# ScalarE schedule of the attention stage: the attention copies of one chunk are spread between the phasor and inverse steps of later work

A Trainium2 kernel in raw Bass, reviewed for correctness before it was run.

## The reference

~~~python
import numpy as np
import jax
import jax.numpy as jnp
def _softmax(x, axis=-1):
    return jax.nn.softmax(x, axis=axis)
def _gelu(x):
    return jax.nn.gelu(x, approximate=True)
def _silu(x):
    return jax.nn.silu(x)
def _sigmoid(x):
    return jax.nn.sigmoid(x)
def _layernorm(x, axis=-1, eps=1e-05):
    m = jnp.mean(x, axis=axis, keepdims=True)
    v = jnp.var(x, axis=axis, keepdims=True)
    return (x - m) / jnp.sqrt(v + eps)
def _scatter_add(tgt, idx, src, axis=0):
    return tgt.at[idx].add(src)
def _segment_sum(src, seg, n):
    return jax.ops.segment_sum(src, seg, n)
kernel_name = 'mk_vit_tower_postln_d1_tok_img1024_r4_55f55a'
def setup_inputs(seed: int=0):
    np.random.seed(seed)
    _w = jnp.asarray
    def _rec_inputs():
        import jax
        import jax.numpy as jnp
        _rk = jax.random.key(seed)
        x = -0.00016672 + 0.999947 * jax.random.normal(jax.random.fold_in(_rk, 1), (64, 3, 96, 96), jnp.float32)
        return x
    x = _rec_inputs()
    def _L0_tok_setup():
        import jax, jax.numpy as jnp
        import numpy as np
        IMG = 96
        PATCH = 16
        C_IN = 3
        EMBED = 256
        NPH = IMG // PATCH
        NUM_PATCHES = NPH * NPH
        PATCH_DIM = PATCH * PATCH * C_IN
        key = jax.random.key(seed)
        k_x, k_w, k_b, k_cls, k_pos = jax.random.split(key, 5)
        x = jax.random.normal(k_x, (64, C_IN, IMG, IMG), dtype=jnp.float32)
        W = jax.random.normal(k_w, (EMBED, PATCH_DIM), dtype=jnp.float32) * (1.0 / np.sqrt(PATCH_DIM))
        b = jax.random.normal(k_b, (EMBED,), dtype=jnp.float32) * 0.01
        cls_token = jax.random.normal(k_cls, (1, 1, EMBED), dtype=jnp.float32) * 0.02
        pos_embed = jax.random.normal(k_pos, (1, NUM_PATCHES + 1, EMBED), dtype=jnp.float32) * 0.02
        return {'x': x, 'W': W, 'b': b, 'cls_token': cls_token, 'pos_embed': pos_embed}
    _L0_tok_all = _L0_tok_setup()
    _L0_tok_in = {k: v for k, v in _L0_tok_all.items() if k in ('W', 'b', 'cls_token', 'pos_embed')}
    del _L0_tok_all
    def _L0_attn_setup():
        import jax, jax.numpy as jnp
        import numpy as np
        DIM = 256
        HEADS = 8
        DIM_HEAD = 64
        DIM_INNER = HEADS * DIM_HEAD
        FRAC_GRAD = 0.5
        SCALE = DIM_HEAD ** (-0.5)
        def _forward(x, gamma, W_qkv, b_qkv, W_a, b_a, W_out, b_out):
            b, n, d = x.shape
            norm = jnp.clip(jnp.linalg.norm(x, axis=-1, keepdims=True), 1e-12)
            xn = x / norm * d ** 0.5 * gamma
            qkv = xn @ W_qkv + b_qkv
            qkv = qkv.reshape(b, n, 3, HEADS, DIM_HEAD)
            qkv = jnp.transpose(qkv, (2, 0, 3, 1, 4))
            q, k, v = (qkv[0], qkv[1], qkv[2])
            q = q * SCALE
            a = xn @ W_a + b_a
            a = a * FRAC_GRAD + jax.lax.stop_gradient(a) * (1.0 - FRAC_GRAD)
            a = a.reshape(b, n, HEADS, DIM_HEAD, 2)
            a = jnp.transpose(a, (0, 2, 1, 3, 4))
            re, im = (a[..., 0], a[..., 1])
            mag = jnp.sqrt(re * re + im * im)
            theta = jnp.arctan2(im, re)
            cum_log_r = jnp.cumsum(jax.nn.log_sigmoid(mag), axis=2)
            cum_theta = jnp.cumsum(theta, axis=2)
            a_cum_real = jnp.exp(cum_log_r) * jnp.cos(cum_theta)
            a_cum_real_inv = 1.0 / jnp.clip(a_cum_real, 1e-10)
            q = q * a_cum_real
            k = k * a_cum_real_inv
            sim = jnp.einsum('bhid,bhjd->bhij', q, k)
            causal_mask = jnp.triu(jnp.ones((n, n), dtype=bool), 1)
            attn = jnp.where(causal_mask, jnp.zeros((), sim.dtype), sim)
            out = jnp.einsum('bhij,bhjd->bhid', attn, v)
            out = jnp.transpose(out, (0, 2, 1, 3)).reshape(b, n, DIM_INNER)
            return out @ W_out + b_out
        key = jax.random.key(seed)
        ks = jax.random.split(key, 8)
        b, n = (1, 1024)
        x = jax.random.normal(ks[0], (b, n, DIM), dtype=jnp.float32)
        gamma = jnp.ones((DIM,), dtype=jnp.float32)
        W_qkv = jax.random.normal(ks[1], (DIM, DIM_INNER * 3), dtype=jnp.float32) * 0.02
        b_qkv = jnp.zeros((DIM_INNER * 3,), dtype=jnp.float32)
        W_a = jax.random.normal(ks[2], (DIM, DIM_INNER * 2), dtype=jnp.float32) * 0.02
        b_a = jnp.zeros((DIM_INNER * 2,), dtype=jnp.float32)
        W_out = jax.random.normal(ks[3], (DIM_INNER, DIM), dtype=jnp.float32) * 0.02
        b_out = jnp.zeros((DIM,), dtype=jnp.float32)
        return {'x': x, 'gamma': gamma, 'W_qkv': W_qkv, 'b_qkv': b_qkv, 'W_a': W_a, 'b_a': b_a, 'W_out': W_out, 'b_out': b_out}
    _L0_attn_all = _L0_attn_setup()
    _L0_attn_in = {k: v for k, v in _L0_attn_all.items() if k in ('gamma', 'W_qkv', 'b_qkv', 'W_a', 'b_a', 'W_out', 'b_out')}
    del _L0_attn_all
    def _L0_ffn_setup():
        import jax, jax.numpy as jnp
        import numpy as np
        T, Z, D_DIM = (8, 512, 256)
        N_EXP, P_SLOT, H = (64, 32, 256)
        LN_EPS = 1e-05
        key = jax.random.key(seed)
        k = jax.random.split(key, 5)
        s = 0.02
        return {'x': jax.random.normal(k[0], (T, Z, D_DIM), dtype=jnp.float32), 'phi_w': jax.random.normal(k[1], (N_EXP * P_SLOT, D_DIM), dtype=jnp.float32) * s, 'phi_b': jax.random.normal(k[2], (N_EXP * P_SLOT,), dtype=jnp.float32) * s, 'expert_w': jax.random.normal(k[3], (N_EXP, D_DIM, H), dtype=jnp.float32) * s, 'expert_b': jax.random.normal(k[4], (N_EXP, H), dtype=jnp.float32) * s}
    _L0_ffn_all = _L0_ffn_setup()
    _L0_ffn_in = {k: v for k, v in _L0_ffn_all.items() if k in ('phi_w', 'phi_b', 'expert_w', 'expert_b')}
    del _L0_ffn_all
    return {'x': x, 'L0_tok_W': _L0_tok_in['W'], 'L0_tok_b': _L0_tok_in['b'], 'L0_tok_cls_token': _L0_tok_in['cls_token'], 'L0_tok_pos_embed': _L0_tok_in['pos_embed'], 'L0_attn_gamma': _L0_attn_in['gamma'], 'L0_attn_W_qkv': _L0_attn_in['W_qkv'], 'L0_attn_b_qkv': _L0_attn_in['b_qkv'], 'L0_attn_W_a': _L0_attn_in['W_a'], 'L0_attn_b_a': _L0_attn_in['b_a'], 'L0_attn_W_out': _L0_attn_in['W_out'], 'L0_attn_b_out': _L0_attn_in['b_out'], 'L0_ffn_phi_w': _L0_ffn_in['phi_w'], 'L0_ffn_phi_b': _L0_ffn_in['phi_b'], 'L0_ffn_expert_w': _L0_ffn_in['expert_w'], 'L0_ffn_expert_b': _L0_ffn_in['expert_b']}
def reference(x, L0_tok_W, L0_tok_b, L0_tok_cls_token, L0_tok_pos_embed, L0_attn_gamma, L0_attn_W_qkv, L0_attn_b_qkv, L0_attn_W_a, L0_attn_b_a, L0_attn_W_out, L0_attn_b_out, L0_ffn_phi_w, L0_ffn_phi_b, L0_ffn_expert_w, L0_ffn_expert_b):
    import jax
    import jax.numpy as jnp
    def _L0_tok_ref(x, W, b, cls_token, pos_embed):
        import jax, jax.numpy as jnp
        import numpy as np
        IMG = 96
        PATCH = 16
        C_IN = 3
        EMBED = 256
        NPH = IMG // PATCH
        NUM_PATCHES = NPH * NPH
        PATCH_DIM = PATCH * PATCH * C_IN
        B, C, H, Wd = x.shape
        nph, npw = (H // PATCH, Wd // PATCH)
        patches = x.reshape(B, C, nph, PATCH, npw, PATCH)
        patches = patches.transpose(0, 2, 4, 1, 3, 5)
        patches = patches.reshape(B, nph * npw, C * PATCH * PATCH)
        proj = jnp.einsum('bnd,ed->bne', patches, W) + b
        cls = jnp.broadcast_to(cls_token, (B, 1, cls_token.shape[-1]))
        out = jnp.concatenate([cls, proj], axis=1) + pos_embed
        return out
    def _L0_attn_ref(x, gamma, W_qkv, b_qkv, W_a, b_a, W_out, b_out):
        import jax, jax.numpy as jnp
        import numpy as np
        DIM = 256
        HEADS = 8
        DIM_HEAD = 64
        DIM_INNER = HEADS * DIM_HEAD
        FRAC_GRAD = 0.5
        SCALE = DIM_HEAD ** (-0.5)
        def _forward(x, gamma, W_qkv, b_qkv, W_a, b_a, W_out, b_out):
            b, n, d = x.shape
            norm = jnp.clip(jnp.linalg.norm(x, axis=-1, keepdims=True), 1e-12)
            xn = x / norm * d ** 0.5 * gamma
            qkv = xn @ W_qkv + b_qkv
            qkv = qkv.reshape(b, n, 3, HEADS, DIM_HEAD)
            qkv = jnp.transpose(qkv, (2, 0, 3, 1, 4))
            q, k, v = (qkv[0], qkv[1], qkv[2])
            q = q * SCALE
            a = xn @ W_a + b_a
            a = a * FRAC_GRAD + jax.lax.stop_gradient(a) * (1.0 - FRAC_GRAD)
            a = a.reshape(b, n, HEADS, DIM_HEAD, 2)
            a = jnp.transpose(a, (0, 2, 1, 3, 4))
            re, im = (a[..., 0], a[..., 1])
            mag = jnp.sqrt(re * re + im * im)
            theta = jnp.arctan2(im, re)
            cum_log_r = jnp.cumsum(jax.nn.log_sigmoid(mag), axis=2)
            cum_theta = jnp.cumsum(theta, axis=2)
            a_cum_real = jnp.exp(cum_log_r) * jnp.cos(cum_theta)
            a_cum_real_inv = 1.0 / jnp.clip(a_cum_real, 1e-10)
            q = q * a_cum_real
            k = k * a_cum_real_inv
            sim = jnp.einsum('bhid,bhjd->bhij', q, k)
            causal_mask = jnp.triu(jnp.ones((n, n), dtype=bool), 1)
            attn = jnp.where(causal_mask, jnp.zeros((), sim.dtype), sim)
            out = jnp.einsum('bhij,bhjd->bhid', attn, v)
            out = jnp.transpose(out, (0, 2, 1, 3)).reshape(b, n, DIM_INNER)
            return out @ W_out + b_out
        return _forward(x, gamma, W_qkv, b_qkv, W_a, b_a, W_out, b_out)
    def _L0_ffn_ref(x, phi_w, phi_b, expert_w, expert_b):
        import jax, jax.numpy as jnp
        import numpy as np
        T, Z, D_DIM = (8, 512, 256)
        N_EXP, P_SLOT, H = (64, 32, 256)
        LN_EPS = 1e-05
        t, z, d = x.shape
        n = expert_w.shape[0]
        p = phi_w.shape[0] // n
        logits = (jnp.einsum('tzd,ed->tze', x, phi_w) + phi_b).reshape(t, z, n, p)
        D = jax.nn.softmax(logits, axis=3)
        C = jax.nn.softmax(logits, axis=2)
        X_tilde = jnp.einsum('tznp,tzd->npd', D, x)
        X_tilde = jnp.clip(X_tilde, -33000.0, 65000.0)
        mu = jnp.mean(X_tilde, axis=-1, keepdims=True)
        var = jnp.mean(jnp.square(X_tilde - mu), axis=-1, keepdims=True)
        X_tilde = (X_tilde - mu) * jax.lax.rsqrt(var + LN_EPS)
        X_tilde = jnp.tanh(X_tilde)
        Y_tilde = jnp.einsum('npd,ndH->npH', X_tilde, expert_w) + expert_b[:, None, :]
        Y = jnp.einsum('tznp,npH->tzH', C, Y_tilde)
        return Y
    h = _L0_tok_ref(x, L0_tok_W, L0_tok_b, L0_tok_cls_token, L0_tok_pos_embed)
    h = _layernorm(h + _L0_attn_ref(h, L0_attn_gamma, L0_attn_W_qkv, L0_attn_b_qkv, L0_attn_W_a, L0_attn_b_a, L0_attn_W_out, L0_attn_b_out), axis=-1)
    h = _layernorm(h + _L0_ffn_ref(h, L0_ffn_phi_w, L0_ffn_phi_b, L0_ffn_expert_w, L0_ffn_expert_b), axis=-1)
    return h
_drawn_inputs = setup_inputs
def setup_inputs(seed=0):
    import zlib
    import numpy as np
    out = dict(_drawn_inputs(seed))
    spreads = {'L0_attn_gamma': (1.0, 0.2),
     'L0_attn_b_qkv': (0.0, 0.1),
     'L0_attn_b_a': (0.0, 0.1),
     'L0_attn_b_out': (0.0, 0.547)}
    factors = {'L0_ffn_phi_b': 31.358}
    for name, (base, spread) in spreads.items():
        noise = np.random.default_rng([zlib.crc32(name.encode()), seed]).standard_normal(out[name].shape)
        drawn = base * np.exp(spread * noise) if base else spread * noise
        out[name] = jnp.asarray(drawn.astype(out[name].dtype))
    for name, factor in factors.items():
        out[name] = (out[name] * factor).astype(out[name].dtype)
    return out
~~~

## The kernel before

This version passed the check below.

Parts that the change does not touch are left out, as marked.

~~~python
import concourse.bass as bass
from concourse import mybir
from contextlib import ExitStack
import math
def vit_tower_kernel(nc, x, tok_w, tok_b, cls_token, pos_embed, gamma, w_qkv, b_qkv, w_a, b_a,
                     w_out, b_out, phi_w, phi_b, expert_w, expert_b, out):
    f32, bf16 = mybir.dt.float32, mybir.dt.bfloat16
    ALU, ACT, AX = mybir.AluOpType, mybir.ActivationFunctionType, mybir.AxisListType
    ds = bass.ds
    NP = 128
    BANK = 512
    IMGS, CIN, IMG, _ = x.shape
    D = tok_w.shape[0]
    T = pos_embed.shape[1]
    PATCH = 16
    SIDE = IMG // PATCH
    KD = D // NP
    TOK = IMGS * T
    KC = CIN * PATCH * PATCH // NP
    XQ = 4
    XB = IMGS // XQ
    XP = XB * SIDE
    PH = SIDE // 2
    INNER = w_out.shape[0]
    NC = INNER // NP
    DH = 64
    GI = 3
    GT = GI * T
    NG = -(-IMGS // GI)
    NPT = 6
    PT = 408
    TP = PT * NPT
    assert TP >= NG * GT and NG % 2 == 0
    NS = phi_w.shape[0]
    NE = expert_w.shape[0]
    SL = NS // NE
    SC = NS // NP
    EC = NP // SL
    HS = NS // 2
    HE = NE // 2
    TT = -(-TOK // NP)
    LASTR = TOK - (TT - 1) * NP
    assert TT % 2 == 1 and TP >= TT * NP
    EPS = 1e-5
    TINY = 2.0 ** -64
    NORM_SHIFT = 20
    ctx = ExitStack()
    with ctx:
        def sem(name):
            return ctx.enter_context(nc.semaphore(name))
        WORDS = 53200
        arena = ctx.enter_context(nc.sbuf_tensor("arena", [NP, WORDS], f32))
        PS = ctx.enter_context(nc.psum_tensor("PS", [NP, 8, BANK], f32))
# ... lines 54 to 77 left out
        AB = 4
# ... lines 79 to 122 left out
        xs = phi_nat
        wo = rc.take(NC, D)
        bo = rc.take(D)
        h1 = rc.take(TT, D)
        h1T = rc.take(KD, TP)
        ost = [rc.take(NC, NP) for _ in range(2)]
        hst = [rc.take(KD, NP) for _ in range(2)]
        yst = [rc.take(D) for _ in range(2)]
# ... lines 131 to 142 left out
        WEB = 5
# ... lines 144 to 149 left out
        h0_dram = nc.dram_tensor("h0_scratch", (KD, NP, TP), f32, kind="Internal").ap()
        v_dram = nc.dram_tensor("v_scratch", (NG * GT, INNER), f32, kind="Internal").ap()
        qk_dram = nc.dram_tensor("qk_scratch", (NC, 2, NP, TP), f32, kind="Internal").ap()
# ... lines 153 to 159 left out
        d_qk = [sem(f"d_qk{i}") for i in range(2)]
        d_grp = [sem(f"d_grp{i}") for i in range(AB)]
        v_st, v_mm, v_cp = sem("v_st"), sem("v_mm"), sem("v_cp")
        c_sq, c_ph = sem("c_sq"), sem("c_ph")
# ... lines 164 to 173 left out
        pj_mm, pj_cp = sem("pj_mm"), sem("pj_cp")
        c_chain, c_m2, c_raw, c_lm, c_ex, c_ln, c_t, c_s, c_mx, c_il, c_inv, c_nw, c_qk = (
            sem(s) for s in ("c_chain", "c_m2", "c_raw", "c_lm", "c_ex", "c_ln", "c_t", "c_s", "c_mx", "c_il", "c_inv",
                             "c_nw", "c_qk"))
        sc_step = sem("sc_step")
        a_s, a_scp, a_mk, a_o, a_ocp = (sem(s) for s in ("a_s", "a_scp", "a_mk", "a_o", "a_ocp"))
        ph_tr, ph_cp = sem("ph_tr"), sem("ph_cp")
        o_mm, o_y, o_bn, o_ve, o_rs, o_h, o_hc, o_tr, o_tc = (
# ... lines 182 to 189 left out
        CREDITS = [(xt_tr, 24), (xt_act, 2), (xt_dve, 2), (pt_mm, 8), (h0_cp, 4), (n_mm, 2), (n_mx, 2), (pj_cp, 4),
                   (v_mm, 2), (v_cp, 2), (d_v[0], 16), (d_v[1], 16), (a_scp, 1), (a_mk, 2), (a_o, AB), (a_ocp, 2),
                   (o_mm, 2), (o_y, 2), (o_hc, 2), (o_tr, 2), (o_tc, 2),
                   (m_lg, 2), (m_sub, 2), (m_dn, 2), (m_x, 2), (e_tc, 2), (e_mm, 2), (e_cp, 2),
# ... lines 194 to 198 left out
        def link(eng, ins, semaphore, value):
            ins.then_inc(semaphore, 1)
            eng.wait_ge(semaphore, value)
        def staggered(eng, n, front, back):
            front(0, 0, 0)
            with eng.Fori(0, (n - 1) // 2) as i:
                front(2 * i + 1, 1, i)
                back(2 * i, 0, i)
                front(2 * i + 2, 0, i + 1)
                back(2 * i + 1, 1, i)
            if n % 2 == 0:
                front(n - 1, 1, n // 2 - 1)
                back(n - 2, 0, n // 2 - 1)
            back(n - 1, (n - 1) % 2, (n - 1) // 2)
        def by_fours(eng, body, first, last):
            with eng.Fori(first // AB, last // AB) as i:
                for u in range(AB):
                    body(AB * i + u, u, i)
            for u in range(last % AB):
                body(last - last % AB + u, u, last // AB)
        def staggered4(eng, n, front, back):
            front(0, 0, 0)
            with eng.Fori(0, (n - 1) // AB) as i:
                for u in range(AB):
                    front(AB * i + (u + 1), (u + 1) % AB, i + (u + 1) // AB)
                    back(AB * i + u, u, i)
            for t in range(AB * ((n - 1) // AB), n - 1):
                front(t + 1, (t + 1) % AB, (t + 1) // AB)
                back(t, t % AB, t // AB)
            back(n - 1, (n - 1) % AB, (n - 1) // AB)
        def tiles(eng, n, body):
            with eng.Fori(0, n // 2) as i:
                body(2 * i, 0, i)
                body(2 * i + 1, 1, i)
            if n % 2:
                body(n - 1, 0, n // 2)
        def by_token(a):
            return a[:, :, 0:TOK].rearrange("p r (b t) -> p r t b", t=T)
        def patch_order(eng, copy, q, par, d, who):
            eng.wait_ge(d_x[par], 16 * CIN * (d + 1))
# ... lines 239 to 242 left out
        HALVES = [slice(0, IMGS // 2 * T), slice(IMGS // 2 * T, TP)]
        block = ctx.enter_context(nc.Block())
        @block.sync
        def _(sp):
# ... lines 247 to 287 left out
            def store_v(n, par, d):
                sp.wait_ge(v_cp, n + 3)
                sp.dma_start(v_dram[ds(n * GT, GT), :], vev[par][0:GT]).then_inc(d_v[par], 16)
            tiles(sp, NG, store_v)
            for c in range(NC):
                if c + 2 < NC:
                    sp.wait_ge(pj_mm, 4 * NPT * (c + 1))
                    sp.wait_ge(pj_cp, 4 + 4 * NPT * (c + 1))
                    load_wc(c + 2)
                if c == 0:
                    sp.wait_ge(d_v[0], 16 + 16 * (NG // 2))
                    sp.wait_ge(d_v[1], 16 + 16 * (NG // 2))
                sp.wait_ge(d_qk[c % 2], 16 * (c // 2 + 1))
                sp.wait_ge(a_o, AB + c * NG)
                def load_group(gi, b, d):
                    sp.wait_ge(a_o, gi + (c * NG + 1))
                    sp.dma_start(qkst[b], qk_dram[c].rearrange("s p n -> p s n")[:, :, ds(gi * GT, GT)]
                                 ).then_inc(d_grp[b], 16)
                    sp.dma_start(vst[b][0:GT], v_dram[ds(gi * GT, GT), c * NP:(c + 1) * NP]).then_inc(d_grp[b], 16)
                by_fours(sp, load_group, 0, NG)
            sp.dma_start(phi_nat, phi_w.rearrange("(c p) d -> p c d", p=NP)).then_inc(d_phi, 16)
            sp.dma_start(wo, w_out.rearrange("(c p) d -> p c d", p=NP)).then_inc(d_wo, 16)
            sp.dma_start(bo, b_out.rearrange("(a n) -> a n", a=1).to_broadcast([NP, D])).then_inc(d_wo, 16)
            sp.wait_ge(a_ocp, 2 + NC * NG)
            def copy_out(t, par, d=None):
                sp.wait_ge(o_mm, t + 1)
                sp.dma_start(ost[par], outT[:, :, ds(t * NP, NP)]).then_inc(d_ost[par], 16)
                sp.dma_start(hst[par], h0_dram.rearrange("k p n -> p k n")[:, :, ds(t * NP, NP)]).then_inc(d_ost[par], 16)
            tiles(sp, TT, copy_out)
            sp.wait_ge(o_mm, 2 + TT)
# ... lines 318 to 328 left out
            for half in range(2):
                base = half * TT
                sp.wait_ge(m_lg, 2 + base)
                def copy_h1(t, par, d=None):
                    if half == 0:
                        wait_apart(sp, o_tc, t + 3)
                    sp.wait_ge(m_lg, t + base + 1)
                    sp.dma_start(hst[par], h1T[:, :, ds(t * NP, NP)]).then_inc(d_hst[par], 16)
                tiles(sp, TT, copy_h1)
            for c in range(WEB, SC):
# ... lines 339 to 341 left out
            def copy_f(t, par, d=None):
                sp.wait_ge(f_lg, t + 1)
                sp.dma_start(hst[par], h1T[:, :, ds(t * NP, NP)]).then_inc(d_hst[par], 16)
            def store(t, par, rows=NP):
                sp.wait_ge(f_o, t + 1)
                sp.dma_start(out[ds(t * NP, rows), :], hn[par][0:rows]).then_inc(d_st[par], 16)
            copy_f(0, 0)
            copy_f(1, 1)
            with sp.Fori(0, TT // 2 - 1) as i:
                copy_f(2 * i + 2, 0)
                store(2 * i, 0)
# ... lines 353 to 361 left out
        def _(pool):
# ... lines 363 to 368 left out
            pool.wait_ge(s_pool, 2)
            g.affine_select(out=ident, in_=ident, compare_op=ALU.not_equal, fill=1.0, base=0,
                            pattern=[[-1, NP]], channel_multiplier=1).then_inc(s_const, 1)
            g.memset(bias3, 0.0).then_inc(s_const, 1)
# ... lines 373 to 376 left out
            for k in range(KD):
                g.memset(h0T[:, k, TOK:TP], 0.0).then_inc(s_const, 1)
            g.affine_select(out=mask, in_=mask, compare_op=ALU.is_ge, fill=0.0, base=0,
                            pattern=[[1, GT]], channel_multiplier=-1).then_inc(s_pool, 1)
            pool.wait_ge(s_pool, 3)
            m3 = mask.rearrange("p (b t) -> p b t", t=T)
            g.affine_select(out=m3, in_=m3, compare_op=ALU.is_ge, fill=0.0, base=0,
                            pattern=[[-T, GI], [0, T]], channel_multiplier=1).then_inc(s_pool, 1)
            pool.wait_ge(s_pool, 4)
            tiles(pool, XQ, lambda q, par, d: patch_order(pool, g.tensor_copy, q, par, d, 2))
            pool.wait_ge(n_xn, KD * NPT)
            def stage(n, par, d):
                pool.wait_ge(v_mm, n + 1)
                g.tensor_copy(xst[par], xnT[:, :, ds(n * GT, GT)]).then_inc(v_st, 1)
            tiles(pool, NG, stage)
            def apply_masks(c):
                base = c * NG
                def apply_mask(gi, b, d):
                    par = b % 2
                    n = gi + base
                    pool.wait_ge(a_scp, n + 2)
                    pool.wait_ge(a_o, n + 3)
                    g.tensor_tensor(smk[par][0:GT], sraw[par][0:GT], mask[0:GT].unsqueeze(1).to_broadcast([GT, 2, GT]),
                                    ALU.mult).then_inc(a_mk, 1)
                by_fours(pool, apply_mask, 0, NG)
            for c in range(NC):
                if c:
                    apply_masks(c - 1)
                pool.wait_ge(c_qk, 3 * (c + 1))
                pool.dma_start(qk_dram[c].rearrange("s p n -> p s n"), qk[c % 2]).then_inc(d_qk[c % 2], 16)
            apply_masks(NC - 1)
            pool.wait_ge(a_ocp, 2 + NC * NG)
            g.memset(h1[LASTR:NP, TT - 1], 0.0).then_inc(s_pool, 1)
            pool.wait_ge(s_pool, 5)
# ... lines 411 to 413 left out
            sel3 = chunk_sel.rearrange("p (e s) -> p e s", s=SL)
            g.affine_select(out=sel3, in_=sel3, compare_op=ALU.is_equal, fill=0.0, base=0,
                            pattern=[[-1, EC], [0, SL]], channel_multiplier=1).then_inc(s_pool, 1)
            pool.wait_ge(s_pool, 8)
# ... lines 418 to 422 left out
            for half in range(2):
                base = half * TT
                pool.wait_ge(m_x, 2 + base)
                def normalise(t, par, d=None):
                    n = t + base
                    pool.wait_ge(m_rc, n + 1)
                    pool.wait_ge(m_x, n + 1)
# ... lines 430 to 449 left out
            combine_norm(0, 0)
            with pool.Fori(0, TT // 2) as i:
                combine_rstd(2 * i, 0)
                combine_norm(2 * i + 1, 1)
# ... lines 454 to 457 left out
        def _(act):
            a = nc.scalar
            for j in range(3):
                act.wait_ge(wt_tr, j + 1)
                a.activation(tokWT[:, 2 * j:2 * j + 2, :].rearrange("p k e -> p (k e)"), PS[:, j, :], ACT.Copy
                             ).then_inc(wt_cp, 1)
            def patch_copies(q, par, d=None):
                act.wait_ge(pt_mm, 4 * q + 4)
                for u in range(0, 2 * KC, 2):
                    act.wait_ge(xt_tr, q * (2 * KC) + u + 25)
                    a.activation(patchT[par][:, u // 2, 0:PH, :].rearrange("p w r -> p (w r)"),
                                 PS[:, u % 4, 0:PH * XP], ACT.Copy).then_inc(xt_act, 1)
            def copy_act(dst, src):
                return a.activation(dst, src, ACT.Copy)
            staggered(act, XQ, lambda q, par, d: patch_order(act, copy_act, q, par, d, 0), patch_copies)
            act.wait_ge(h0_cp, 4 + 4 * XQ)
            act.wait_ge(h0_cls, 1)
            act.wait_ge(s_const, 9)
            def norm_square(n, par, d=None):
                act.wait_ge(n_mm, n + 1)
                a.activation(nsq[par], h0T[:, :, ds(n * PT, PT)], ACT.Square).then_inc(n_sq, 1)
            def norm_rsqrt(n, par, d=None):
                act.wait_ge(n_mx, n + 3)
                a.activation(nl[par], nx[par], ACT.Ln, scale=2.0 ** NORM_SHIFT).then_inc(n_ln, 1)
                act.wait_ge(n_ln, n + 1)
                a.activation(nr[par], nl[par], ACT.Exp, scale=-0.5, bias=0.5 * NORM_SHIFT * math.log(2.0)
                             ).then_inc(n_rs, 1)
            staggered(act, NPT, norm_square, norm_rsqrt)
            def project_copies(c):
                par = c % 2
                act.wait_ge(d_wc[par], 80 * (c // 2 + 1))
                if c == 0:
                    act.wait_ge(n_xn, KD * NPT)
                    act.wait_ge(d_h0, 16 * KD)
                else:
                    act.wait_ge(c_ph, 4 * c)
                if c >= 2:
                    act.wait_ge(d_qk[par], 16 * (c // 2))
                with act.Fori(0, NPT) as n:
                    cols = ds(n * PT, PT)
                    u0 = (n + c * NPT) * 4
                    for tag, (dst, b) in enumerate(((raw[:, 0, cols], 3), (raw[:, 1, cols], 4),
                                                    (qk[par][:, 0, cols], 0), (qk[par][:, 1, cols], 1))):
                        act.wait_ge(pj_mm, u0 + tag + 1)
                        a.activation(dst, PS[:, tag, 0:PT], ACT.Identity, bias=bc[par][:, b:b + 1]).then_inc(pj_cp, 1)
            def phasor_scale(c):
                act.wait_ge(pj_cp, 4 + 4 * NPT * (c + 1))
                if c:
                    act.wait_ge(c_qk, 3 * c)
                for cols in HALVES:
                    for part in range(2):
                        a.activation(mag[:, part, cols], raw[:, part, cols], ACT.Square).then_inc(c_sq, 1)
                for h, cols in enumerate(HALVES):
                    act.wait_ge(c_m2, 2 * c + h + 1)
                    act.wait_ge(c_raw, 2 * c + h + 1)
                    a.activation(mag[:, 0, cols], mag[:, 0, cols], ACT.Ln).then_inc(c_lm, 1)
                for scale in (0.5, -1.0):
                    for h, cols in enumerate(HALVES):
                        if scale > 0:
                            act.wait_ge(c_lm, 2 * c + h + 1)
                        else:
                            act.wait_ge(c_ex, 4 * c + h + 1)
                        a.activation(mag[:, 1, cols], mag[:, 0 if scale > 0 else 1, cols], ACT.Exp, scale=scale
                                     ).then_inc(c_ex, 1)
                for h, cols in enumerate(HALVES):
                    act.wait_ge(c_ex, 4 * c + h + 3)
                    a.activation(mag[:, 1, cols], mag[:, 1, cols], ACT.Ln, bias=1.0).then_inc(c_ln, 1)
                for h, cols in enumerate(HALVES):
                    act.wait_ge(c_t, 2 * c + h + 1)
                    a.activation(mag[:, 0, cols], mag[:, 0, cols], ACT.Exp, scale=-1.0).then_inc(c_s, 1)
            def inverse(c):
                for h, cols in enumerate(HALVES):
                    act.wait_ge(c_mx, 2 * c + h + 1)
                    a.activation(mag[:, 1, cols], mag[:, 0, cols], ACT.Ln).then_inc(c_il, 1)
                for h, cols in enumerate(HALVES):
                    act.wait_ge(c_il, 2 * c + h + 1)
                    a.activation(mag[:, 1, cols], mag[:, 1, cols], ACT.Exp, scale=-1.0).then_inc(c_inv, 1)
            def values(n, par, d):
                act.wait_ge(v_mm, n + 3)
                act.wait_ge(d_v[par], 16 * d + 16)
                a.activation(vev[par][0:GT], PS[0:GT, 4 + par, :], ACT.Copy).then_inc(v_cp, 1)
            def attend_copies(c):
                base = c * NG
                def front(gi, b, d):
                    n = gi + base
                    act.wait_ge(a_s, n + 1)
                    act.wait_ge(a_mk, n + 1)
                    a.activation(sraw[b % 2][0:GT], PS[0:GT, 4:6, 0:GT], ACT.Copy).then_inc(a_scp, 1)
                def back(gi, b, d):
                    n = gi + base
                    act.wait_ge(a_o, n + AB + 1)
                    a.activation(outT[:, c, ds(gi * GT, GT)], PS[:, 6 + b % 2, 0:GT], ACT.Copy).then_inc(a_ocp, 1)
                staggered4(act, NG, front, back)
            project_copies(0)
            tiles(act, NG, values)
            for c in range(NC):
                phasor_scale(c)
                if c + 1 < NC:
                    project_copies(c + 1)
                if c:
                    attend_copies(c - 1)
                inverse(c)
            attend_copies(NC - 1)
            for j in range(2 * KD * 2):
                act.wait_ge(ph_tr, j + 1)
                k, s = j // 4, j % 4
                a.activation(phiT[:, k, s * BANK:(s + 1) * BANK], PS[:, s, :], ACT.Copy).then_inc(ph_cp, 1)
            def keep_h1(t, par, rows=NP):
                act.wait_ge(o_h, t + 1)
                a.activation(h1[0:rows, ds(t, 1), :], hn[par][0:rows].unsqueeze(1), ACT.Copy).then_inc(o_hc, 1)
                act.wait_ge(o_tr, t + 3)
                a.activation(h1T[:, :, ds(t * NP, rows)],
                             PS[:, 6 + par, 0:D].rearrange("p (k n) -> p k n", k=KD)[:, :, 0:rows], ACT.Copy
                             ).then_inc(o_tc, 1)
            act.wait_ge(s_pad, 1)
            with act.Fori(0, TT // 2) as i:
                keep_h1(2 * i, 0)
                keep_h1(2 * i + 1, 1)
            keep_h1(TT - 1, 0, LASTR)
            for half in range(2):
                def dispatch_exp(t, par, d=None):
                    act.wait_ge(m_sub, t + half * TT + 3)
                    a.activation(dl[par], dl[par], ACT.Exp).then_inc(m_exp, 1)
                tiles(act, TT, dispatch_exp)
            act.wait_ge(e_nb, 1)
            for j in range(SC):
                a.activation(xs[:, j], xs[:, j], ACT.Tanh, bias=est[:, j, 4:5], scale=est[:, j, 3:4]).then_inc(e_th, 1)
            for j in range(SC):
                act.wait_ge(e_tr, j + 1)
                act.wait_ge(e_mm, j + 1)
                a.activation(xtT[j % 2], PS[:, j % 2, 0:D].rearrange("p (k n) -> p k n", k=KD), ACT.Copy).then_inc(e_tc, 1)
            def combine_exp(t, par, d=None):
                act.wait_ge(f_sub, t + 2)
                a.activation(cl[par], cl[par], ACT.Exp).then_inc(f_exp, 1)
            def combine_copies(t, par, d=None):
                act.wait_ge(f_y, t + 1)
                for b in range(4):
                    act.wait_ge(f_tr, 4 * t + b + 9)
                    a.activation(ct[par][:, 4 * b:4 * b + 4, :],
                                 PS[:, 4 + b % 2, :].rearrange("p (j n) -> p j n", n=NP), ACT.Copy).then_inc(f_tc, 1)
            act.wait_ge(e_mm, 2 + SC)
            combine_exp(0, 0)
            with act.Fori(0, TT // 2) as i:
                combine_copies(2 * i, 0)
                combine_exp(2 * i + 1, 1)
                combine_copies(2 * i + 1, 1)
                combine_exp(2 * i + 2, 0)
            combine_copies(TT - 1, 0)
        @block.vector
        def _(dve):
# ... lines 608 to 615 left out
            def patch_copies(q, par, d=None):
# ... lines 617 to 621 left out
                for j in range(4):
                    e, half = j // 2, j % 2
                    dve.wait_ge(pt_mm, 8 + 4 * q + j + 1)
                    src = PS[:, 4 + j, 0:PH * XP].rearrange("p (w b s) -> p s b w", w=PH, b=XB)
                    dst = h0T[:, e, ds(q * (XB * T), XB * T)].rearrange("p (b t) -> p b t", t=T)[:, :, 1:T] \
                        .rearrange("p b (s w) -> p s b w", s=SIDE)
                    add = posT[:, e, 1:T].rearrange("p (s w) -> p s w", s=SIDE)
# ... lines 629 to 632 left out
                    ins.then_inc(h0_cp, 1)
            staggered(dve, XQ, lambda q, par, d: patch_order(dve, v.tensor_copy, q, par, d, 1), patch_copies)
            v.tensor_copy(h0T[:, :, 0:TOK].rearrange("p k (b t) -> p k b t", t=T)[:, :, :, 0],
                          posT[:, :, 0:1].to_broadcast([NP, KD, IMGS])).then_inc(h0_cls, 1)
# ... lines 637 to 648 left out
            def norm_apply(n, par, d=None):
# ... lines 650 to 653 left out
                for k in range(KD):
                    v.scalar_tensor_tensor(xnT[:, k, ds(n * PT, PT)], h0T[:, k, ds(n * PT, PT)], gam[:, k:k + 1],
                                           nr[par], ALU.mult, ALU.mult).then_inc(n_xn, 1)
            staggered(dve, NPT, norm_max, norm_apply)
# ... lines 658 to 664 left out
            for c in range(NC):
                par = c % 2
                dve.wait_ge(pj_cp, 4 + 4 * NPT * (c + 1))
                for h, cols in enumerate(HALVES):
                    l0 = 3 * (2 * c + h)
                    dve.wait_ge(c_sq, 4 * c + 2 * h + 2)
                    link(dve, v.tensor_tensor(mag[:, 0, cols], mag[:, 0, cols], mag[:, 1, cols], ALU.add), c_chain, l0 + 1)
                    link(dve, v.tensor_scalar(mag[:, 1, cols], mag[:, 0, cols], TINY, math.sqrt(TINY), ALU.is_lt, ALU.mult),
                         c_chain, l0 + 2)
                    v.tensor_scalar(mag[:, 0, cols], mag[:, 0, cols], TINY, None, ALU.max).then_inc(c_m2, 1)
                    link(dve, v.tensor_tensor(raw[:, 0, cols], raw[:, 0, cols], mag[:, 1, cols], ALU.add), c_chain, l0 + 3)
                    dve.sem_inc(c_raw, 1)
                for h, cols in enumerate(HALVES):
                    dve.wait_ge(c_ln, 2 * c + h + 1)
                    v.scalar_tensor_tensor(mag[:, 0, cols], mag[:, 0, cols], 0.5, mag[:, 1, cols], ALU.mult, ALU.add
                                           ).then_inc(c_t, 1)
                for h, cols in enumerate(HALVES):
                    dve.wait_ge(c_s, 2 * c + h + 1)
                    v.scalar_tensor_tensor(pha[:, 0, cols], raw[:, 1, cols], -1.0, mag[:, 0, cols], ALU.mult, ALU.mult
                                           ).then_inc(c_ph, 1)
                    v.tensor_tensor(pha[:, 1:3, cols], raw[:, :, cols],
                                    mag[:, 0:1, cols].to_broadcast([NP, 2, cols.stop - cols.start]), ALU.mult).then_inc(c_ph, 1)
                dve.wait_ge(c_ph, 4 * (c + 1))
                s0 = c * (1 + 2 * (T - 1))
                link(dve, v.tensor_copy(ct_[:, :, 0, :], pt_[:, 1:3, 0, :][:, ::-1]), sc_step, s0 + 1)
                UN = 4
                with dve.Fori(0, (T - 1) // UN) as i:
                    for u in range(UN):
                        t = i * UN + (u + 1)
                        n = s0 + 1 + 2 * (i * UN + u)
                        before = ct_[:, :, ds(i * UN + u, 1), :].rearrange("p j o b -> p o j b").to_broadcast([NP, 2, 2, IMGS])
                        by = turn[:, :, :, ds(t, 1), :].rearrange("p g j o b -> p g j (o b)")
                        link(dve, v.tensor_tensor(terms, before, by, ALU.mult), sc_step, n + 1)
                        link(dve, v.tensor_tensor(ct_[:, :, ds(t, 1), :], terms[:, ::-1, 0].unsqueeze(2),
                                                  terms[:, ::-1, 1].unsqueeze(2), ALU.add), sc_step, n + 2)
                for cols in HALVES:
                    v.tensor_scalar(mag[:, 0, cols], cum[:, 1, cols], 1e-10, None, ALU.max).then_inc(c_mx, 1)
                v.tensor_tensor(qk[par][:, 0], qk[par][:, 0], cum[:, 1], ALU.mult).then_inc(c_qk, 1)
                for h, cols in enumerate(HALVES):
                    dve.wait_ge(c_inv, 2 * c + h + 1)
                    link(dve, v.tensor_tensor(inv[:, cols], mag[:, 0, cols], mag[:, 1, cols], ALU.mult), c_nw, 4 * c + 2 * h + 1)
                    link(dve, v.scalar_tensor_tensor(inv[:, cols], inv[:, cols], 2.0, mag[:, 1, cols], ALU.subtract, ALU.mult),
                         c_nw, 4 * c + 2 * h + 2)
                    v.scalar_tensor_tensor(qk[par][:, 1, cols], inv[:, cols], -1.0, qk[par][:, 1, cols], ALU.mult, ALU.mult
# ... lines 709 to 724 left out
            for half in range(2):
                base = half * TT
                dve.wait_ge(m_dn, 2 + base)
                def dispatch(t, par, d=None):
                    n = t + base
                    lg = PS[:, 2 * par:2 * par + 2, :].rearrange("p b f -> p (b f)").rearrange("p (n s) -> p n s", s=SL)
                    ex = dl[par].rearrange("p (n s) -> p n s", s=SL)
# ... lines 732 to 740 left out
                for b in range(4):
                    dve.wait_ge(m_x, 2 + base + TT)
                    v.tensor_scalar(xs[:, (half * 4 + b) * 2:(half * 4 + b) * 2 + 2].rearrange("p j d -> p (j d)"),
                                    PS[:, 4 + b, :], -33000.0, 65000.0, ALU.max, ALU.min).then_inc(x_cp, 1)
# ... lines 745 to 769 left out
            def combine_stats(t, par, d=None):
                dve.wait_ge(f_y, t + 3)
                link(dve, v.tensor_tensor(yst[par].unsqueeze(1), PS[:, 6 + par:7 + par, 0:D], h1[:, ds(t, 1), :], ALU.add),
                     f_yb, t + 3)
                v.bn_stats(bn6[par], yst[par]).then_inc(f_bn, 1)
# ... lines 775 to 783 left out
            combine_sum(0, 0)
            with dve.Fori(0, TT // 2) as i:
                combine_front(2 * i + 1, 1)
                combine_stats(2 * i, 0)
# ... lines 788 to 796 left out
        def _(pe):
# ... lines 798 to 812 left out
            def patches(q, par, d):
                for done in x_ord:
                    pe.wait_ge(done, 2 * q + 2)
                for u in range(2 * KC):
                    kc, half = u // 2, u % 2
                    pe.wait_ge(xt_act if u % 2 == 0 else xt_dve, 6 * q + u // 2 + 1)
                    for w in range(PH):
                        ins = t_.transpose(PS[:, u % 4, w * XP:(w + 1) * XP], xord[par][0:XP, kc, half * PH + w],
# ... lines 821 to 842 left out
            def project(c):
                par = c % 2
                pe.wait_ge(d_wc[par], 80 * (c // 2 + 1))
                with pe.Fori(0, NPT) as n:
                    u0 = (n + c * NPT) * 4
                    for tag in range(4):
                        pe.wait_ge(pj_cp, u0 + tag + 1)
                        for k in range(KD):
                            if tag < 2:
                                w = wc[par][:, k, 2:4, :].rearrange("p s n -> p (s n)")[:, tag::2]
                            else:
                                w = wc[par][:, k, tag - 2, :]
                            ins = t_.matmul(PS[:, tag, 0:PT], w, xnT[:, k, ds(n * PT, PT)], start=k == 0, stop=k == KD - 1)
                        ins.then_inc(pj_mm, 1)
            def values(n, par, d):
                pe.wait_ge(v_st, n + 1)
                pe.wait_ge(v_cp, n + 1)
                bank = PS[0:GT, 4 + par, :]
                t_.matmul(bank, ones3[0:65, 0:GT], bias3[0:65, NS:NS + INNER], start=True, stop=False)
                for k in range(KD):
                    ins = t_.matmul(bank, xst[par][:, k], wv[:, k], start=False, stop=k == KD - 1)
                ins.then_inc(v_mm, 1)
            def attend(c):
                base = c * NG
                uses = [len(range(b, NG, AB)) for b in range(AB)]
                def front(gi, b, d):
                    n = gi + base
                    pe.wait_ge(d_grp[b], 32 * (d + (c * uses[b] + 1)))
                    pe.wait_ge(a_scp, n + 1)
                    for h in range(2):
                        rows = slice(h * DH, (h + 1) * DH)
                        ins = t_.matmul(PS[0:GT, 4 + h, 0:GT], qkst[b][rows, 1], qkst[b][rows, 0], start=True, stop=True)
                    ins.then_inc(a_s, 1)
                def back(gi, b, d):
                    n = gi + base
                    pe.wait_ge(a_mk, n + 3)
                    pe.wait_ge(a_ocp, n + 1)
                    for h in range(2):
                        ins = t_.matmul(PS[h * DH:(h + 1) * DH, 6 + b % 2, 0:GT], vst[b][0:GT, h * DH:(h + 1) * DH],
                                        smk[b % 2][0:GT, h], start=True, stop=True)
                    ins.then_inc(a_o, 1)
                staggered4(pe, NG, front, back)
            project(0)
            pe.wait_ge(d_wv, 16)
            tiles(pe, NG, values)
            project(1)
            pe.wait_ge(v_cp, 2 + NG)
            for c in range(NC):
                if 1 <= c and c + 1 < NC:
                    project(c + 1)
                if c:
                    attend(c - 1)
            attend(NC - 1)
            pe.wait_ge(d_phi, 16)
            for k in range(KD):
# ... lines 898 to 904 left out
            def out_product(t, par, d):
                pe.wait_ge(d_ost[par], 32 * d + 32)
                pe.wait_ge(o_y, t + 1)
                pe.wait_ge(a_ocp, 2 + NC * NG)
                for k in range(KD):
                    t_.matmul(PS[:, 4 + par, k * NP:(k + 1) * NP], hst[par][:, k], ident, start=k == 0, stop=False,
                              skip_group_check=True)
                for c in range(NC):
                    ins = t_.matmul(PS[:, 4 + par, 0:D], ost[par][:, c], wo[:, c], start=False, stop=c == NC - 1,
                                    skip_group_check=True)
                ins.then_inc(o_mm, 1)
# ... lines 916 to 921 left out
            out_product(0, 0, 0)
            with pe.Fori(0, TT // 2) as i:
                out_product(2 * i + 1, 1, i)
                out_transpose(2 * i, 0)
# ... lines 926 to 928 left out
            def logits(bank, col, n_banks, par):
                for s in range(n_banks):
                    cols = slice(col + s * BANK, col + (s + 1) * BANK)
                    t_.matmul(PS[:, bank + s, :], ones3[0:65], bias3[0:65, cols], start=True, stop=False)
                    for k in range(KD):
                        ins = t_.matmul(PS[:, bank + s, :], hst[par][:, k], phiT[:, k, cols], start=False, stop=k == KD - 1)
                return ins
            pe.wait_ge(ph_cp, 8)
            pe.wait_ge(o_y, 2 + TT)
            pe.wait_ge(o_tc, 2 + TT)
            for half in range(2):
                base = half * TT
                if half:
                    pe.wait_ge(x_cp, 4)
                pe.wait_ge(m_sub, 2 + base)
                for b in range(4):
                    t_.matmul(PS[:, 4 + b, :], zeros3[0:1], bias3[0:1, 0:BANK], start=True, stop=False)
                def dispatch_logits(t, par, d):
                    n = t + base
                    pe.wait_ge(d_hst[par], 16 * (half * ((TT + 1) // 2 if par == 0 else TT // 2) + d + 1))
                    pe.wait_ge(m_sub, n + 1)
                    logits(2 * par, half * HS, 2, par).then_inc(m_lg, 1)
                def accumulate(t, par, last=False):
                    pe.wait_ge(m_dn, t + base + 3)
                    for j in range(SC // 2):
                        ins = t_.matmul(PS[:, 4 + j // 2, (j % 2) * D:(j % 2 + 1) * D], dn[par][:, j * NP:(j + 1) * NP],
# ... lines 955 to 1025 left out
_INS = ['x', 'L0_tok_W', 'L0_tok_b', 'L0_tok_cls_token', 'L0_tok_pos_embed', 'L0_attn_gamma', 'L0_attn_W_qkv',
        'L0_attn_b_qkv', 'L0_attn_W_a', 'L0_attn_b_a', 'L0_attn_W_out', 'L0_attn_b_out', 'L0_ffn_phi_w',
        'L0_ffn_phi_b', 'L0_ffn_expert_w', 'L0_ffn_expert_b']
def kernel(**inputs):
# ... lines 1030 to 1035 left out
    for name in _INS:
        a = _np.ascontiguousarray(inputs[name])
        arrays[f"in_{name}_dram"] = a
        args.append(nc.dram_tensor(f"in_{name}_dram", a.shape, _mybir.dt.from_np(a.dtype), kind="ExternalInput").ap())
    n_img, n_tok, n_ch = inputs['x'].shape[0], inputs['L0_tok_pos_embed'].shape[1], inputs['L0_tok_W'].shape[0]
    args.append(nc.dram_tensor("out_0_dram", (n_img * n_tok, n_ch), _mybir.dt.float32, kind="ExternalOutput").ap())
# ... lines 1042 to 1045 left out
~~~

## The change

The ScalarE program used to run all attention copies of chunk c-1 in one block before `inverse(c)`, so VectorE waited for the inverse while ScalarE served attention. The new version runs only the first groups up front in `attend_start`. It then places the remaining groups, in portions given by `BETWEEN`, between the activation passes of `inverse(c)` and `phasor_scale(c + 1)`. The last two chunks are finished after the loop, and all other engines keep their programs.

~~~diff
--- before.py
+++ after.py
@@ -499,66 +499,85 @@
                     for tag, (dst, b) in enumerate(((raw[:, 0, cols], 3), (raw[:, 1, cols], 4),
                                                     (qk[par][:, 0, cols], 0), (qk[par][:, 1, cols], 1))):
                         act.wait_ge(pj_mm, u0 + tag + 1)
                         a.activation(dst, PS[:, tag, 0:PT], ACT.Identity, bias=bc[par][:, b:b + 1]).then_inc(pj_cp, 1)
+            def attend_front(c, gi, b):
+                n = gi + c * NG
+                act.wait_ge(a_s, n + 1)
+                act.wait_ge(a_mk, n + 1)
+                a.activation(sraw[b % 2][0:GT], PS[0:GT, 4:6, 0:GT], ACT.Copy).then_inc(a_scp, 1)
+            def attend_back(c, gi, b):
+                act.wait_ge(a_o, gi + (c * NG + AB + 1))
+                a.activation(outT[:, c, ds(gi * GT, GT)], PS[:, 6 + b % 2, 0:GT], ACT.Copy).then_inc(a_ocp, 1)
+            BETWEEN = [9, 10, 11, 12, 13, 15, 17, 19, 21, NG]
+            def attend_start(c):
+                attend_front(c, 0, 0)
+                with act.Fori(0, BETWEEN[0] // AB) as i:
+                    for u in range(AB):
+                        attend_front(c, AB * i + (u + 1), (u + 1) % AB)
+                        attend_back(c, AB * i + u, u)
+            def attend_between(c, step):
+                if c < 0:
+                    return
+                for gi in range(BETWEEN[step - 1], BETWEEN[step]):
+                    attend_front(c, gi, gi % AB)
+                    attend_back(c, gi - 1, (gi - 1) % AB)
+                if step == len(BETWEEN) - 1:
+                    attend_back(c, NG - 1, (NG - 1) % AB)
             def phasor_scale(c):
                 act.wait_ge(pj_cp, 4 + 4 * NPT * (c + 1))
                 if c:
                     act.wait_ge(c_qk, 3 * c)
-                for cols in HALVES:
+                for h, cols in enumerate(HALVES):
                     for part in range(2):
                         a.activation(mag[:, part, cols], raw[:, part, cols], ACT.Square).then_inc(c_sq, 1)
+                    attend_between(c - 2, 3 + h)
                 for h, cols in enumerate(HALVES):
                     act.wait_ge(c_m2, 2 * c + h + 1)
                     act.wait_ge(c_raw, 2 * c + h + 1)
                     a.activation(mag[:, 0, cols], mag[:, 0, cols], ACT.Ln).then_inc(c_lm, 1)
-                for scale in (0.5, -1.0):
-                    for h, cols in enumerate(HALVES):
-                        if scale > 0:
-                            act.wait_ge(c_lm, 2 * c + h + 1)
-                        else:
-                            act.wait_ge(c_ex, 4 * c + h + 1)
-                        a.activation(mag[:, 1, cols], mag[:, 0 if scale > 0 else 1, cols], ACT.Exp, scale=scale
-                                     ).then_inc(c_ex, 1)
+                attend_between(c - 2, 5)
+                for h, cols in enumerate(HALVES):
+                    act.wait_ge(c_lm, 2 * c + h + 1)
+                    a.activation(mag[:, 1, cols], mag[:, 0, cols], ACT.Exp, scale=0.5).then_inc(c_ex, 1)
+                attend_between(c - 2, 6)
+                for h, cols in enumerate(HALVES):
+                    act.wait_ge(c_ex, 4 * c + h + 1)
+                    a.activation(mag[:, 1, cols], mag[:, 1, cols], ACT.Exp, scale=-1.0).then_inc(c_ex, 1)
+                attend_between(c - 2, 7)
                 for h, cols in enumerate(HALVES):
                     act.wait_ge(c_ex, 4 * c + h + 3)
                     a.activation(mag[:, 1, cols], mag[:, 1, cols], ACT.Ln, bias=1.0).then_inc(c_ln, 1)
+                attend_between(c - 2, 8)
                 for h, cols in enumerate(HALVES):
                     act.wait_ge(c_t, 2 * c + h + 1)
                     a.activation(mag[:, 0, cols], mag[:, 0, cols], ACT.Exp, scale=-1.0).then_inc(c_s, 1)
+                attend_between(c - 2, 9)
             def inverse(c):
                 for h, cols in enumerate(HALVES):
                     act.wait_ge(c_mx, 2 * c + h + 1)
                     a.activation(mag[:, 1, cols], mag[:, 0, cols], ACT.Ln).then_inc(c_il, 1)
+                attend_between(c - 1, 1)
                 for h, cols in enumerate(HALVES):
                     act.wait_ge(c_il, 2 * c + h + 1)
                     a.activation(mag[:, 1, cols], mag[:, 1, cols], ACT.Exp, scale=-1.0).then_inc(c_inv, 1)
+                attend_between(c - 1, 2)
             def values(n, par, d):
                 act.wait_ge(v_mm, n + 3)
                 act.wait_ge(d_v[par], 16 * d + 16)
                 a.activation(vev[par][0:GT], PS[0:GT, 4 + par, :], ACT.Copy).then_inc(v_cp, 1)
-            def attend_copies(c):
-                base = c * NG
-                def front(gi, b, d):
-                    n = gi + base
-                    act.wait_ge(a_s, n + 1)
-                    act.wait_ge(a_mk, n + 1)
-                    a.activation(sraw[b % 2][0:GT], PS[0:GT, 4:6, 0:GT], ACT.Copy).then_inc(a_scp, 1)
-                def back(gi, b, d):
-                    n = gi + base
-                    act.wait_ge(a_o, n + AB + 1)
-                    a.activation(outT[:, c, ds(gi * GT, GT)], PS[:, 6 + b % 2, 0:GT], ACT.Copy).then_inc(a_ocp, 1)
-                staggered4(act, NG, front, back)
             project_copies(0)
             tiles(act, NG, values)
             for c in range(NC):
                 phasor_scale(c)
                 if c + 1 < NC:
                     project_copies(c + 1)
                 if c:
-                    attend_copies(c - 1)
+                    attend_start(c - 1)
                 inverse(c)
-            attend_copies(NC - 1)
+            for step in range(3, len(BETWEEN)):
+                attend_between(NC - 2, step)
+            staggered4(act, NG, lambda gi, b, d: attend_front(NC - 1, gi, b), lambda gi, b, d: attend_back(NC - 1, gi, b))
             for j in range(2 * KD * 2):
                 act.wait_ge(ph_tr, j + 1)
                 k, s = j // 4, j % 4
                 a.activation(phiT[:, k, s * BANK:(s + 1) * BANK], PS[:, s, :], ACT.Copy).then_inc(ph_cp, 1)
~~~

## The check

The check is the build for the chip, then a run in the instruction-level simulator with its race detector on. The run must end, and the outputs must be finite and agree with the reference within bounds. The ways it can end:

A. it passes
B. a data race: two accesses to the same memory (SBUF, PSUM or DRAM) that nothing orders, a PSUM bank conflict among them
C. a semaphore race: a wait that different increments can meet, or an increment or clear that is not ordered with a wait and can change what the wait sees
D. deadlock or hang: instructions wait on each other for ever, whether the build finds the cycle, the simulator stops, or the run times out
E. NaN or inf turns up in an output or on the way
F. wrong values: finite, but they differ from the reference by more than the check allows
G. a read of memory that was never written or still holds another tile's data, or an access out of bounds
H. the build refuses the kernel: no space, an operand or instruction that the hardware rules do not allow, or a check of the builder such as low-precision accumulation
I. the chip stops the program with an error

## The review, before the run

Only the ScalarE instruction order changes. The risks are lost or repeated groups, a cycle between in-order engines, and an ordering that the old block gave for free.

**Coverage of groups.** NG = ceil(64/3) = 22 and NC = 4. `attend_start` issues front 0, then two trips of four, giving fronts 1..8 and backs 0..7. `BETWEEN` has ten entries, so steps are 1..9. Step 1 does front 9 and back 8, and step 9 does `range(21, 22)`, front 21 and back 20, then back 21. Each chunk gets 22 fronts and 22 backs in the old order: front t+1, back t.

**Placement per chunk.** Chunk 0 starts at c=1, does steps 1–2 in `inverse(1)` and steps 3–9 in `phasor_scale(2)`. Chunk 1 ends in `phasor_scale(3)`. Chunk 2 does steps 1–2 in `inverse(3)` and 3–9 after the loop. Chunk 3 uses `staggered4`. Negative chunks return early. `a_ocp` ends at 2 + 88, as waited.

**PE order.** PE runs project(2), attend(0), project(3), attend(1), attend(2), attend(3). ScalarE runs project_copies(2), all of attend(0), project_copies(3), then attend(1). The orders agree, so `pj_cp` and `a_scp` waits close no cycle.

**Pool.** `apply_masks(c - 1)` precedes the store of `qk[c % 2]`, so that store is now later. project_copies(3) waits `d_qk[1] >= 16`. It follows front 21 of chunk 0, which brings `a_scp` to the required 23. The store also needs `c_qk >= 6`, which follows `inverse(1)`, already issued. This is the tightest chain, and it closes.

**SP.** load_wc(3) follows the chunk 0 group loads, whose last wait is `a_o >= 22`, or 18 backs. PE reaches those without project(3). Chunk 1 loads need `d_qk[1]`, which arrives before `attend_start(1)` can block for good.

**Attention waits inside the phasor.** They depend on PE, Pool and SP work for an older chunk, whose qk is already computed. They need no VectorE result of the current chunk, so VectorE waiting for `c_lm`- or `c_il`-driven work only waits longer.

**Semaphore values.** The split Exp loops keep the numbering: scale 0.5 gives `c_ex` 4c+1 and 4c+2, scale -1 waits for 4c+h+1 and gives 4c+3 and 4c+4, and Ln waits 4c+h+3. `c_sq`, `c_lm`, `c_ln`, `c_s`, `c_il` and `c_inv` keep order and count. Back waits `gi + (c * NG + AB + 1)`, equal to the old `n + AB + 1`.

**Attention buffers.** `sraw[b % 2]` is rewritten after `a_mk >= n + 1` with credit 2, so mask n-2 is done. Banks 4–5 are released by `a_scp`, banks 6–7 by `a_ocp`. Projection uses banks 0–3, so there is no new bank overlap.

**Phasor buffers.** `mag` is still rewritten only after `c_qk >= 3 * c`; `raw` only after `c_ph >= 4 * c`; `qk[par]` only after `d_qk`. Interposed Copy instructions touch only `sraw`, `outT` and PSUM.

**Phase end.** The `phi_nat` load follows chunk 3's group loads, hence its `c_qk`, hence `inverse(3)`. ScalarE's leftover work for chunk 2 precedes that and touches no phasor buffer.

**Numerics and build.** The same activations run with the same operands. Loop index expressions have the old form, and the unrolled groups use plain integers.

**Least trusted place.** The arena layout is mostly not shown. Attention of chunk c-1 now overlaps the VectorE writes of `inv` after `inverse(c)` has begun, which the old order excluded. If `inv` shared words with `sraw`, `smk`, `qkst` or `vst`, this would be a race. It is used only by VectorE, and dead phasor planes are the natural home for it, so a clash is unlikely.

Chances: A 0.87, B 0.05, C 0.01, D 0.03, E 0.005, F 0.015, G 0.005, H 0.01, I 0.005.

Forecast: A

## The result

The version passed the check.

## Which parts matter

Each of these was run through the same check:

- the change without its part at lines 507 to 521 (from `for cols in HALVES:`) of the kernel before: deadlocked ("DeadlockException: Deadlock detected! / simulate(): machine quiescent with 18 timeline(s) still parked — deadlock: /   core 0 I-1653: parked on SemWait { wait: SyncWait { sync_type: semaphore, id: 180, ant_name: Some("a_s"), wait_mode: sem_ge_imm, wait_value: Some(20), wait_reg: None }, receive_overhead_ns: 4 }")
- the change without its part at lines 539 to 560 (from `def attend_copies(c):`) of the kernel before: failed with a data race ("RaceCondition: Single-core race (core 0) / WRITE(arena) without proper synchronization with prior op WRITE(arena) which is Activation instruction #230, but this WRITE is only synchronized with Activation instructions through #229. / Prior Instruction I-1632 : ACT Activation wait:S[a_mk]>=11 out=[dt.float32@arena_set+5236:[[53200, 111], [1, 222]]] in=[dt.float32@PS_set+2048:[[4096, 111], [512, 2], [1, 111]], 0, 1, 0] func=ActivationFunctionType.Copy  update:S[a_scp]++1")

## Why

The change moves ScalarE's attention copies and leaves every other engine's program alone. It needs each group to be copied exactly once, in the old order, and ScalarE's new order to close no cycle.

**Each group once.** `attend_start` issues fronts 0 to 8 and backs 0 to 7. With `BETWEEN = [9, 10, 11, 12, 13, 15, 17, 19, 21, NG]` and NG = 22, step 1 does front 9 and back 8. Step 9 does front 21 and backs 20 and 21. The run without lines 507 to 521 shows what a gap does. It removes steps 3 to 7 from `phasor_scale`, so fronts 11 to 18 of chunk 0 are missing. In ScalarE's order, chunk 0's front 19 (step 8, `phasor_scale(2)`) is then the next attention copy after its back 9. In PE's order, front 12 stands before front 19.

ScalarE waits for `a_s` >= 20, the quoted value. By the counts, PE stops at front 12, which waits `a_scp >= 13`. The credit of 1 and ScalarE fronts 0 to 10 make only 12. PE's own wait is counted out, not quoted.

**No group twice.** The run without lines 539 to 560 keeps the old `attend_copies` beside the steps, so chunk 0's fronts from 9 and backs from 8 come again. The prior write has `wait:S[a_mk]>=11`, which is n + 1 for group 10 of chunk 0.

Up to the last Exp of `inverse(1)`, ScalarE's activations are 3 + 8 + 24 + 18 + 24 + 22 + 14 + 24 + 4 + 14 + 24 + 44 + 6 = 229. The 8 is two ordering copies per trip, read from `pe.wait_ge(done, 2 * q + 2)`. So #230 is the repeated front 10 of step 2. `phasor_scale(2)` waits for `c_qk` >= 6, which covers ScalarE through that last Exp, #229.

The next write of the same `sraw` buffer is front 12 in step 4. Its wait, `a_mk` >= 13, was met by the first pass, so it does not order this write after #230. The message does not name this second writer; it follows from the code.

**Reuse of `sraw` in the passing version.** Front 12 waits for `a_mk` >= 13. Credit 2 plus masks 0 to 10 make 13. Mask 10 waited for `a_scp` >= 12, which includes front 10. The order therefore runs through Pool. The wait works only because each group raises the counter once.

**Order against PE.** PE runs `project(3)` after `attend(0)`. ScalarE finishes chunk 0 in step 9 of `phasor_scale(2)`, before `project_copies(3)`. Had step 9 come after it, ScalarE would stop in `project_copies(3)` at `d_qk[1]` >= 16: Pool stores that chunk after mask 21 of chunk 0, which needs front 21. PE's `project(3)` stands behind back 21, which needs the same mask (not run).

**The first entry.** `BETWEEN[0] // AB` trips of four give fronts 1 to 8, and step 1 starts at 9 with no gap because 9 is one more than a multiple of 4. A value of 10 would skip front 9, a gap like that of the first run (not run).

**The tail.** Chunk 2 has no `phasor_scale(4)`, so `for step in range(3, len(BETWEEN)):` finishes it before chunk 3. Leaving out only that loop was not run.

The evidence does not settle how near the `d_qk` and `a_ocp` chains come to a cycle, or whether the new order is faster. The passing run reported no clash of `inv` with attention buffers, but the layout lines that would explain why are left out.

## On a chip

The pass leaves open the time gained and the accuracy of Exp and Ln on silicon: no chip run is shown. The Trainium skill's "ScalarE: Activation LUTs" page gives exp a measured error of up to 165 ULP, and says that copy is in every table set, so the interposed Copy activations should need no table load of their own.

## The review in hindsight

The forecast was right. The deciding step was "Each chunk gets 22 fronts and 22 backs in the old order", counted from `BETWEEN` and the two trips of `attend_start`. Both partial runs turn on that count: a gap deadlocks and a repeat races. The second deciding step was setting PE's sequence of `project` and `attend` beside ScalarE's new sequence.

It also noted that `sraw[b % 2]` is rewritten after `a_mk >= n + 1` with credit 2, "so mask n-2 is done". That is the order which the repeated groups lose in the second run.

One sentence is loose. "ScalarE's leftover work for chunk 2 precedes that" holds for the `phi_nat` load, but not for `inverse(3)`, which the sentence before it names. Steps 3 to 9 of chunk 2 are issued after `inverse(3)`. The conclusion stands: the last group load of chunk 3 waits for `a_o` >= 88, that is credit 4 and 84 PE backs, and the 84th of these waits for `a_ocp` >= 84, that is credit 2 and 82 ScalarE backs, which include all 66 of chunks 0 to 2. The doubt about `inv` was a fair one, and the passing run reported no race there.

## What to carry to other kernels

When a loop over groups is cut into portions placed between other steps, list the groups each portion issues and check that the union is every group once, in order. A missing group can starve a partner engine and deadlock. A repeated group can meet its wait at once, because the counter is already past the value, so the wait no longer orders the repeat and the buffer can race. Then compare the new order with each partner engine's own order.
